# A change to a kernel

A Trainium2 kernel in raw Bass. Each change is traced through the code before it is run; then its result is given, and at the end why.

## The inputs

From the reference program:

~~~python
kernel_name = 'mk_xattn_ffn_d1_seqx_r4_c83f6c'
~~~

The reference program's inputs, by name, type and shape:

~~~text
x: float32 [8, 256, 256]
ctx_1024: float32 [8, 120, 256]
mask_BxS2_bf1: bool [8, 120]
L0_xattn_Wq: float32 [256, 256]
L0_xattn_bq: float32 [256]
L0_xattn_Wkv: float32 [256, 512]
L0_xattn_bkv: float32 [512]
L0_xattn_Wp: float32 [256, 256]
L0_xattn_bp: float32 [256]
L0_ffn_ln1_g: float32 [256]
L0_ffn_ln1_b: float32 [256]
L0_ffn_w1: float32 [1024, 256]
L0_ffn_b1: float32 [1024]
L0_ffn_ln2_g: float32 [1024]
L0_ffn_ln2_b: float32 [1024]
L0_ffn_w2: float32 [256, 1024]
L0_ffn_b2: float32 [256]
~~~

## The kernel

This version passes the check below. Parts that the changes do not touch are left out, as marked.

~~~python
from contextlib import ExitStack
import concourse.bass as bass
from concourse import mybir
ALU = mybir.AluOpType
ACT = mybir.ActivationFunctionType
F32 = mybir.dt.float32
BF16 = mybir.dt.bfloat16
F16 = mybir.dt.float16
I32 = mybir.dt.int32
U8 = mybir.dt.uint8
X = mybir.AxisListType.X
P = 128
LN_EPS = 1e-5
CLIP = 1e-5
ROUND = 1.5 * 2.0 ** 23
SHIFT = 1536.0
MASKED = 2.0 ** 126
RSQRT_MAGIC = 1597463007.0
def xattn_ffn(nc, x, ctxT, mask, maskT, Wq, bqT, Wkv, bkT, bv, Wp, bp, g1, b1n, w1T, b1, g2, b2n, w2T, b2, out):
    B, T, D = x.shape
    S = ctxT.shape[2]
    HID = w1T.shape[1]
    HD = 16
    H = D // HD
    NT = T // P
    NK = D // P
    NH = HID // P
    HPM = P // HD
    CH = 4
    NC = H // CH
    NG = H // 2
    HC = HID // 512
    PARTS = ((0, 0), (0, 1), (0, 2), (1, 0), (1, 1), (2, 0))
    R = len(PARTS)
    QK = R * HD
    VW = HD + 1
    ctx = ExitStack()
    with ctx:
        sb = lambda name, shape, dt=F32: ctx.enter_context(nc.sbuf_tensor(name, shape, dt))
        ps = lambda name: ctx.enter_context(nc.psum_tensor(name, [P, 512], F32))
        sem = lambda name: ctx.enter_context(nc.semaphore(name))
        wq = sb("wq", [P, NK, D])
        wkv = sb("wkv", [P, NK, 2 * D])
        wp = sb("wp", [P, NK, D])
        w1q = sb("w1q", [P, NK, HID], BF16)
        w2q = sb("w2q", [P, NH, D], BF16)
        wraw = sb("wraw", [P, 2, NK * HID])
        wtmp = sb("wtmp", [P, NK * HID])
        wsum = sb("wsum", [P, 2])
        wmean = sb("wmean", [P, 2])
        wscale = sb("wscale", [P, 2])
        wmean127 = sb("wmean127", [P, 2])
# ... lines 53 to 55 left out
        bv_row = sb("bv_row", [P, D])
        bp_row = sb("bp_row", [P, D])
        b2_row = sb("b2_row", [P, D])
        g1_row = sb("g1_row", [P, D])
        b1n_row = sb("b1n_row", [P, D])
        g2_row = sb("g2_row", [P, HID])
        b2n_row = sb("b2n_row", [P, HID])
        b1_f = sb("b1_f", [1, 2, HID])
        b1_part = sb("b1_part", [1, 3, HID], BF16)
        b1s = sb("b1s", [R, HID], BF16)
# ... lines 66 to 72 left out
        ones = sb("ones", [P, P])
        sel = sb("sel", [2 * H, H, S], BF16)
        x_raw = [sb(f"x_raw{p}", [P, NT, D]) for p in range(2)]
        xb = [sb(f"xb{p}", [P, NT, D]) for p in range(2)]
        cT = [sb(f"cT{p}", [P, NK, S]) for p in range(2)]
        xn = sb("xn", [P, NT, D])
# ... lines 79 to 86 left out
        kst = [sb(f"kst{p}", [QK + 1, H, S], BF16) for p in range(2)]
        q_spill = [nc.dram_tensor(f"q_spill{p}", [3, D, T], BF16, kind="Internal").ap() for p in range(2)]
        k_spill = [nc.dram_tensor(f"k_spill{p}", [3, D, S], BF16, kind="Internal").ap() for p in range(2)]
# ... lines 90 to 98 stand in the diff
        pT = sb("pT", [S, H, T])
        rden = sb("rden", [P, NT, H])
        o_sb = sb("o_sb", [P, NT, D])
        oT = sb("oT", [P, NT, NK, P])
        x1 = [sb(f"x1_{p}", [P, NT, D]) for p in range(2)]
# ... lines 104 to 112 stand in the diff
        deq1 = sb("deq1", [P, NT])
        inv1 = sb("inv1", [P, NT])
# ... lines 115 to 122 left out
        negmu = sb("negmu", [P, NT])
        usq = sb("usq", [P, NT])
        var3 = sb("var3", [P, NT])
        rs3 = sb("rs3", [P, NT])
        tmp3 = sb("tmp3", [P, NT])
        nb3 = sb("nb3", [P, NT])
# ... lines 129 to 135 left out
        sc = [ps("ps_sc0"), ps("ps_sc1")]
        pv = ps("pv")
        pg = [ps("pg0"), ps("pg1")]
        pa = ps("pa")
# ... lines 140 to 146 stand in the diff
        s_b1s = sem("s_b1s")
        s_const = sem("s_const")
        s_pset = sem("s_pset")
        s_vset = sem("s_vset")
        s_wabs = sem("s_wabs")
        s_wtot = sem("s_wtot")
# ... lines 153 to 159 stand in the diff
        s_xnT = sem("s_xnT")
        s_q_ps = sem("s_q_ps")
# ... lines 162 to 164 left out
        s_v = sem("s_v")
# ... lines 166 to 168 left out
        s_stok = sem("s_stok")
        s_max = sem("s_max")
        s_mch = sem("s_mch")
        s_mT_ps = sem("s_mT_ps")
        s_mT = sem("s_mT")
# ... lines 174 to 181 left out
        s_x1 = sem("s_x1")
# ... lines 183 to 187 left out
        s_q1b = sem("s_q1b")
        s_g1 = sem("s_g1")
        s_gelu = sem("s_gelu")
        s_mu = sem("s_mu")
# ... lines 192 to 200 left out
        s_deq = sem("s_deq")
        s_y = sem("s_y")
        s_out = sem("s_out")
        def wait(eng, s, value):
# ... lines 205 to 237 stand in the diff
            def load(b, p):
                wait(sp, s_xn, 1 * (b - 1))
                wait(sp, s_xb, 1 * (b - 1))
                sp.dma_start(x_raw[p][:, :, :], x[b].rearrange("(t p) d -> p t d", p=P)).then_inc(s_x[p], 16)
                wait(sp, s_kv_ps, 1 * (b - 1))
                sp.dma_start(cT[p][:, :, :], ctxT[b].rearrange("(k p) s -> p k s", p=P)).then_inc(s_c[p], 16)
            def stack(b, p):
                wait(sp, s_stack[p], NSTACK * 8 * (b - p))
                sp.wait_ge(s_split, 8 * b + 4)
# ... lines 247 to 259 left out
            def store(b):
                for t in range(NT):
                    sp.wait_ge(s_y, NT * b + t + 1)
                    sp.dma_start(out[b, t * P:(t + 1) * P, :], y[:, t, :]).then_inc(s_out, 16)
# ... lines 264 to 305 stand in the diff
            def build(ins, n):
                ins.then_inc(s_const, 1)
# ... lines 308 to 318 left out
            for half in range(2):
                build(nc.gpsimd.affine_select(out=sel[:, :, :], in_=sel[:, :, :], compare_op=ALU.not_equal, fill=1.0,
                                              base=-H * half, pattern=[[-1, H], [0, S]], channel_multiplier=1), 11 + half)
# ... lines 322 to 337 stand in the diff
                nc.gpsimd.tensor_tensor(xb[p][:, :, :], x_raw[p][:, :, :],
                                        bp_row[:, :].rearrange("p (o d) -> p o d", o=1).to_broadcast([P, NT, D]),
                                        ALU.add).then_inc(s_xb, 1)
            def split(b, p):
                wait(pool, s_spill[1 - p], 16 * (b + p))
                c = Chain(pool, s_split, 8, b)
                for s, n, f, rest, parts in ((s_qf, NK, q_f, q_rest, q_part), (s_kf, NK, k_f, k_rest, k_part)):
                    pool.wait_ge(s, n * (b + 1))
                    c.step(nc.gpsimd.tensor_scalar(parts[:, 0], f[:, :, :], 1.0, 0.0, ALU.mult, ALU.add))
                    c.step(nc.gpsimd.tensor_tensor(rest[:, :, :], f[:, :, :], parts[:, 0], ALU.subtract))
                    c.step(nc.gpsimd.tensor_scalar(parts[:, 1], rest[:, :, :], 1.0, 0.0, ALU.mult, ALU.add))
                    c.step(nc.gpsimd.tensor_tensor(parts[:, 2], rest[:, :, :], parts[:, 1], ALU.subtract))
                c.end()
            def scale_parts(b):
                pool.wait_ge(s_q1h, b + 1)
                wait(pool, s_q1T, NT * b)
                c = Chain(pool, s_scale1, 4, b)
                wide = lambda a, n: a.rearrange("p (t o) -> p t o", o=1).to_broadcast([P, NT, n])
                c.step(nc.gpsimd.tensor_scalar(s_part[:, :, 0:3], wide(inv1[:, :], 3), 1.0, 0.0, ALU.mult, ALU.add))
                c.step(nc.gpsimd.tensor_tensor(rest1[:, :], inv1[:, :], s_part[:, :, 0], ALU.subtract))
                c.step(nc.gpsimd.tensor_scalar(s_part[:, :, 3:5], wide(rest1[:, :], 2), 1.0, 0.0, ALU.mult, ALU.add))
# ... lines 359 to 364 stand in the diff
                                        b2_row[:, :].rearrange("p (o d) -> p o d", o=1).to_broadcast([P, NT, D]),
                                        ALU.add).then_inc(s_x1b, 1)
            def gain(b, t):
                pool.wait_ge(s_xh, NT * b + t + 1)
                wait(pool, s_q2h, NT * b)
                nc.gpsimd.tensor_tensor(hh[:, t, :], u[:, t, :], g2_row[:, :], ALU.mult).then_inc(s_gain, 1)
            def quantise(b, t):
                pool.wait_ge(s_hh, 5 * (NT * b + t + 1))
# ... lines 373 to 394 stand in the diff
                act.wait_ge(s_xnT_ps, b + 1)
                nc.scalar.activation(xnT[:, :, :].rearrange("p k t -> p (k t)"), pa[:, :], ACT.Copy).then_inc(s_xnT, 1)
            def queries(b):
                act.wait_ge(s_q_ps, b + 1)
                wait(act, s_split, 8 * b)
                for m in range(NK):
                    nc.scalar.activation(q_f[:, m, :], pa[:, m * T:(m + 1) * T], ACT.Identity,
                                         bias=bq_col[:, m:m + 1], scale=HD ** -0.5).then_inc(s_qf, 1)
            def keys(b):
                act.wait_ge(s_kv_ps, b + 1)
                wait(act, s_split, 8 * b)
                for m in range(NK):
                    nc.scalar.activation(k_f[:, m, :], pb[:, m * S:(m + 1) * S], ACT.Identity,
                                         bias=bk_col[:, m:m + 1]).then_inc(s_kf, 1)
# ... lines 409 to 425 left out
            def gelu(b, t):
                for c in range(HC):
                    act.wait_ge(s_g1, HC * (NT * b + t) + c + 1)
                    if c == 0:
                        wait(act, s_gain, NT * b)
                    nc.scalar.activation(u[:, t, c * 512:(c + 1) * 512], pg[c][:, :], ACT.Gelu,
                                         scale=deq1[:, t:t + 1], accum_out=usum[:, t, c:c + 1]).then_inc(s_gelu, 1)
            def squares(b, t):
                act.wait_ge(s_mu, NT * b + t + 1)
                wait(act, s_usq, NT * b + t)
                nc.scalar.activation(junk[:, :], u[:, t, :], ACT.Square, bias=negmu[:, t:t + 1],
                                     accum_out=usq[:, t:t + 1]).then_inc(s_usq, 1)
            def normalise_hidden(b, t):
# ... lines 439 to 446 stand in the diff
                    for t in range(NT):
# ... lines 448 to 469 stand in the diff
                pe.wait_ge(s_xn, b + 1)
                wait(pe, s_qf, NK * b)
                for t in range(NT):
                    for k in range(NK):
                        last = nc.tensor.transpose(pa[:, k * T + t * P:k * T + (t + 1) * P],
                                                   xn[:, t, k * P:(k + 1) * P], ident[:, :])
                last.then_inc(s_xnT_ps, 1)
            def queries(b):
                pe.wait_ge(s_xnT, b + 1)
                for m in range(NK):
                    for k in range(NK):
                        last = nc.tensor.matmul(pa[:, m * T:(m + 1) * T], wq[:, k, m * P:(m + 1) * P],
                                                xnT[:, k, :], start=(k == 0), stop=(k == NK - 1))
# ... lines 483 to 489 stand in the diff
                                                cT[p][:, k, :], start=(k == 0), stop=(k == NK - 1))
                for k in range(NK):
# ... lines 492 to 502 stand in the diff
                        pe.wait_ge(s_max, NC * NT * b + n - 1)
                    for j in range(CH):
                        last = nc.tensor.matmul(sc[n % 2][:, j * S:(j + 1) * S],
                                                qst[p][:, c * CH + j, t * P:(t + 1) * P], kst[p][:, c * CH + j, :],
                                                start=True, stop=True)
# ... lines 508 to 514 stand in the diff
                                        ident_bf[:, :]).then_inc(s_mT_ps, 1)
            def key_scores(b, p, g):
                if g == 0:
                    pe.wait_ge(s_mT, b + 1)
                if g < 2:
                    pe.wait_ge(s_max, NC * NT * (b + 1) - 1 + g)
                else:
                    pe.wait_ge(s_exp, NG * b + g - 1)
                for j in range(2):
                    h = 2 * g + j
                    dst = sc[g % 2][0:S, j * T:(j + 1) * T]
                    nc.tensor.matmul(dst, kst[p][0:QK, h, :], qst[p][0:QK, h, :], start=True, stop=False)
                    last = nc.tensor.matmul(dst, sel[:, h, :], mT[:, :], start=False, stop=True)
                last.then_inc(s_sT, 1)
            def values(b, p, t, g):
                pe.wait_ge(s_exp, NG * b + g + 1)
                if g == 0:
                    pe.wait_ge(s_v, b + 1)
                    wait(pe, s_o, NT * b + t)
                for h in (2 * g, 2 * g + 1):
                    last = nc.tensor.matmul(pv[:, h * VW:(h + 1) * VW], pT[:, h, t * P:(t + 1) * P], vaug[p][:, h, :],
                                            start=True, stop=True)
# ... lines 537 to 545 stand in the diff
                    last = nc.tensor.transpose(pb[:, k * P:(k + 1) * P], o_sb[:, t, k * P:(k + 1) * P], ident[:, :])
                last.then_inc(s_oT_ps, 1)
                pe.wait_ge(s_oT, NT * b + t + 1)
                for k in range(NK):
                    last = nc.tensor.matmul(pb[:, 256:256 + D], oT[:, t, k, :], wp[:, k, :],
# ... lines 551 to 556 stand in the diff
                    wait(pe, s_q2b, NT * b)
                else:
                    pe.wait_ge(s_q1b, 2 * (NT * b + t))
# ... lines 560 to 565 left out
                for c in range(HC):
                    cols = slice(c * 512, (c + 1) * 512)
                    if t == 0:
                        wait(pe, s_y, NT * b)
                    else:
                        pe.wait_ge(s_gelu, HC * (NT * b + t - 1) + c + 1)
                    for k in range(NK):
                        nc.tensor.matmul(pg[c][:, :], q1b[:, t, k, :], w1q[:, k, cols], start=(k == 0), stop=False)
# ... lines 574 to 579 stand in the diff
                    pe.wait_ge(s_q2b, NT * b + t)
                for k in range(NH):
                    last = nc.tensor.transpose(pf[:, k * P // 2:(k + 1) * P // 2].bitcast(F16),
                                               q2h[:, t, k * P:(k + 1) * P], ident_h[:, :])
                last.then_inc(s_q2T, 1)
                pe.wait_ge(s_q2b, NT * b + t + 1)
                pe.wait_ge(s_gelu, HC * NT * (b + 1))
                for k in range(NH):
# ... lines 588 to 671 stand in the diff
                nc.vector.reciprocal(rden[:, t, :], acc[:, :, HD]).then_inc(s_rden, 1)
                dve.wait_ge(s_rden, NT * b + t + 1)
                nc.vector.tensor_tensor(o_sb[:, t, :].rearrange("p (h d) -> p h d", h=H), acc[:, :, 0:HD],
                                        rden[:, t, :].rearrange("p (h o) -> p h o", o=1).to_broadcast([P, H, HD]),
                                        ALU.mult).then_inc(s_o, 1)
            def first_residual(b, p, t):
                dve.wait_ge(s_wp, NT * b + t + 1)
# ... lines 679 to 696 stand in the diff
                c.step(nc.vector.tensor_reduce(amax1[:, :], h1[:, :, :], X, ALU.max, apply_absolute_value=True))
                c.step(nc.vector.tensor_scalar(amax1[:, :], amax1[:, :], CLIP, None, ALU.max))
                c.step(nc.vector.reciprocal(sc1[:, :], amax1[:, :]))
                c.step(nc.vector.tensor_scalar(sc1[:, :], sc1[:, :], 127.0, None, ALU.mult))
                wait(dve, s_gelu, HC * NT * b)
                c.step(nc.vector.tensor_scalar(deq1[:, :], amax1[:, :], wmean127[:, 0:1], None, ALU.mult))
                wait(dve, s_scale1, 4 * b)
# ... lines 704 to 706 left out
                for t in range(NT):
                    last = nc.vector.tensor_scalar(q1h[:, t, :], h1[:, t, :], sc1[:, t:t + 1], SHIFT,
                                                   ALU.mult, ALU.add)
                last.then_inc(s_q1h, 1)
            def hidden_stats(b):
                for t in range(NT):
                    dve.wait_ge(s_gelu, HC * (NT * b + t + 1))
                    nc.vector.tensor_scalar(negmu[:, t:t + 1], usum[:, t, 0:1], usum[:, t, 1:2], -1.0 / HID,
# ... lines 715 to 726 stand in the diff
                c = Chain(dve, s_hh, 5 * NT, b)
                c.k = 5 * t
                c.step(nc.vector.tensor_tensor(hh[:, t, :], hh[:, t, :], b2n_row[:, :], ALU.add))
                c.step(nc.vector.tensor_reduce(amax2[:, t:t + 1], hh[:, t, :], X, ALU.max, apply_absolute_value=True))
                c.step(nc.vector.tensor_scalar(amax2[:, t:t + 1], amax2[:, t:t + 1], CLIP, None, ALU.max))
                c.step(nc.vector.reciprocal(deq2[:, t:t + 1], amax2[:, t:t + 1]))
                wait(dve, s_q2h, NT * b)
                c.step(nc.vector.tensor_scalar(sc2[:, t:t + 1], deq2[:, t:t + 1], 127.0, None, ALU.mult))
            def second_T(b, t):
                dve.wait_ge(s_q2T, NT * b + t + 1)
                wait(dve, s_g2, NT * b)
                nc.vector.tensor_scalar(q2b[:, t].rearrange("p k t -> p (k t)"), pf[:, :].bitcast(F16), -SHIFT, None,
# ... lines 739 to 804 stand in the diff
    from concourse import mybir as _mybir
# ... lines 806 to 830 left out
~~~

## The check

Each version is built for the chip and then run in the instruction-level simulator with its race detector on. The run must end, and the outputs must be finite and agree with the reference within bounds. A version can fail by a data race, a semaphore race, a deadlock, NaN or inf, wrong values, a read of memory that it has not written, or a refusal by the build. The simulator fills memory that was never written with NaN and refuses most reads of bytes that still belong to an earlier tile.

## Change 1, to the kernel above

~~~diff
--- before.py
+++ after.py
@@ -90,9 +90,9 @@
         vaug = [sb(f"vaug{p}", [S, H, VW]) for p in range(2)]
         st1 = sb("st1", [P, NT, 6])
         mv1 = sb("mv1", [P, NT, 2])
-        var1 = sb("var1", [P, NT])
-        rs1 = sb("rs1", [P, NT])
-        tmp1 = sb("tmp1", [P, NT])
+        var12 = sb("var12", [P, 2 * NT])
+        rs12 = sb("rs12", [P, 2 * NT])
+        tmp12 = sb("tmp12", [P, 2 * NT])
         negm = sb("negm", [P, NT, H])
         m_part = sb("m_part", [P, NT, 2 * H], BF16)
         mT = sb("mT", [2 * H, T], BF16)
@@ -104,9 +104,6 @@
         x1b = sb("x1b", [P, NT, D])
         st2 = sb("st2", [P, NT, 6])
         mv2 = sb("mv2", [P, NT, 2])
-        var2 = sb("var2", [P, NT])
-        rs2 = sb("rs2", [P, NT])
-        tmp2 = sb("tmp2", [P, NT])
         h1 = sb("h1", [P, NT, D])
         amax1 = sb("amax1", [P, NT])
         sc1 = sb("sc1", [P, NT])
@@ -140,7 +137,9 @@
         pb = ps("pb")
         pf = ps("pf")
         s_wproj = sem("s_wproj")
-        s_rows = sem("s_rows")
+        s_attn_rows = sem("s_attn_rows")
+        s_ffn_rows = sem("s_ffn_rows")
+        s_wp_in = sem("s_wp_in")
         s_wraw = [sem("s_w1raw"), sem("s_w2raw")]
         s_mask = sem("s_mask")
         s_b1 = sem("s_b1")
@@ -153,7 +152,9 @@
         s_wqt = sem("s_wqt")
         s_x = [sem("s_x_p0"), sem("s_x_p1")]
         s_c = [sem("s_c_p0"), sem("s_c_p1")]
-        s_ln1 = sem("s_ln1")
+        s_st1 = sem("s_st1")
+        s_st2 = sem("s_st2")
+        s_rs = sem("s_rs")
         s_xn = sem("s_xn")
         s_xb = sem("s_xb")
         s_xnT_ps = sem("s_xnT_ps")
@@ -205,33 +206,36 @@
             if not isinstance(value, int) or value > 0:
                 eng.wait_ge(s, value)
         class Chain:
-            def __init__(self, eng, s, per, b):
-                self.eng, self.s, self.per, self.b, self.k = eng, s, per, b, 0
-            def step(self, ins):
+            def __init__(self, eng, s, per, b, k=0):
+                self.eng, self.s, self.per, self.b, self.k = eng, s, per, b, k
+            def done(self):
+                wait(self.eng, self.s, self.per * self.b + self.k)
+            def count(self, ins):
                 ins.then_inc(self.s, 1)
                 self.k += 1
-                self.eng.wait_ge(self.s, self.per * self.b + self.k)
+            def step(self, ins):
+                self.count(ins)
+                self.done()
             def end(self):
                 assert self.k == self.per, (self.k, self.per)
-        def rsqrt(c, v, yv, t):
-            c.step(nc.vector.tensor_scalar(t.bitcast(I32), v.bitcast(I32), 1, None, ALU.logical_shift_right))
-            c.step(nc.vector.tensor_scalar(yv.bitcast(I32), t.bitcast(I32), -1.0, RSQRT_MAGIC, ALU.mult, ALU.add))
-            for _ in range(3):
-                c.step(nc.vector.scalar_tensor_tensor(t, yv, -0.5, v, ALU.mult, ALU.mult))
-                c.step(nc.vector.tensor_tensor(t, t, yv, ALU.mult))
-                c.step(nc.vector.scalar_tensor_tensor(yv, t, 1.5, yv, ALU.add, ALU.mult))
+        def rsqrt_step(k, v, yv, t):
+            if k == 0:
+                return nc.vector.tensor_scalar(t.bitcast(I32), v.bitcast(I32), 1, None, ALU.logical_shift_right)
+            if k == 1:
+                return nc.vector.tensor_scalar(yv.bitcast(I32), t.bitcast(I32), -1.0, RSQRT_MAGIC, ALU.mult, ALU.add)
+            if k % 3 == 2:
+                return nc.vector.scalar_tensor_tensor(t, yv, -0.5, v, ALU.mult, ALU.mult)
+            if k % 3 == 0:
+                return nc.vector.tensor_tensor(t, t, yv, ALU.mult)
+            return nc.vector.scalar_tensor_tensor(yv, t, 1.5, yv, ALU.add, ALU.mult)
         RSQRT = 11
         LN3 = 1 + RSQRT + 1
-        FRONT = 5 + RSQRT + NT + 8
+        STATS = 2 * NT + 1
+        FRONT = NT + 8
         NSTACK = 1 + 2 * R
-        def steps(engine, prologue, step):
-            step(-1, 0, prep=True)
-            step(0, 1, prep=True, att=True)
-            for i in range(1, B - 1, 2):
-                step(i, 0, prep=True, att=True, feed=True)
-                step(i + 1, 1, prep=True, att=True, feed=True)
-            step(B - 1, 0, att=True, feed=True)
-            step(B, 1, feed=True)
+        def steps(step):
+            for i in range(-1, B + 2):
+                step(i, (i + 1) % 2, prep=i + 1 < B, att=0 <= i < B, expand=0 <= i - 1 < B, reduce=0 <= i - 2)
         block = ctx.enter_context(nc.Block())
         @block.sync
         def _(sp):
@@ -264,42 +268,36 @@
             load(0, 0)
             sp.dma_start(wq[:, :, :], Wq.rearrange("(k p) n -> p k n", p=P)).then_inc(s_wproj, 16)
             sp.dma_start(bq_raw[:, :], bqT).then_inc(s_wproj, 16)
+            sp.dma_start(wkv[:, :, :], Wkv.rearrange("(k p) n -> p k n", p=P)).then_inc(s_wproj, 16)
             sp.dma_start(bk_col[:, :], bkT).then_inc(s_wproj, 16)
-            sp.dma_start(wkv[:, :, :], Wkv.rearrange("(k p) n -> p k n", p=P)).then_inc(s_wproj, 16)
             sp.dma_start(mask_row_u8[:, :], mask.rearrange("b s -> (b s)").rearrange("(o n) -> o n", o=1)).then_inc(s_mask, 16)
             sp.dma_start(mask_col_u8[:, :], maskT).then_inc(s_mask, 16)
-            for row, src in ((bv_row, bv), (bp_row, bp), (b2_row, b2), (g1_row, g1), (b1n_row, b1n)):
-                sp.dma_start(row[:, :], src.rearrange("(o n) -> o n", o=1).to_broadcast([P, D])).then_inc(s_rows, 16)
-            for row, src in ((g2_row, g2), (b2n_row, b2n)):
-                sp.dma_start(row[:, :], src.rearrange("(o n) -> o n", o=1).to_broadcast([P, HID])).then_inc(s_rows, 16)
-            sp.dma_start(b1_f[:, 0, :], b1.rearrange("(o n) -> o n", o=1)).then_inc(s_b1, 16)
-            sp.dma_start(wraw[:, 0, :].rearrange("p (k n) -> p k n", k=NK),
-                         w1T.rearrange("(k p) n -> p k n", p=P)).then_inc(s_wraw[0], 16)
-            sp.dma_start(wraw[:, 1, :].rearrange("p (k n) -> p k n", k=NH),
-                         w2T.rearrange("(k p) n -> p k n", p=P)).then_inc(s_wraw[1], 16)
-            sp.dma_start(wp[:, :, :], Wp.rearrange("(k p) n -> p k n", p=P)).then_inc(s_rows, 16)
-            sp.wait_ge(s_pset, 5)
-            for r, (_, j) in enumerate(PARTS):
-                sp.dma_start(b1s[r:r + 1, :], b1_part[0:1, j, :]).then_inc(s_b1s, 16)
-            def step(i, p, prep=False, att=False, feed=False):
+            for row, src in ((bv_row, bv), (bp_row, bp)):
+                sp.dma_start(row[:, :], src.rearrange("(o n) -> o n", o=1).to_broadcast([P, D])).then_inc(s_attn_rows, 16)
+            load(1, 1)
+            def step(i, p, prep, att, expand, reduce):
+                if prep and i > -1 and i + 2 < B:
+                    load(i + 2, 1 - p)
                 if prep:
                     stack(i + 1, p)
-                if feed:
-                    store(i - 1)
-            load(1, 1)
-            step(-1, 0, prep=True)
-            load(2, 0)
-            step(0, 1, prep=True)
-            for i in range(1, B - 3, 2):
-                load(i + 2, 1)
-                step(i, 0, prep=True, feed=True)
-                load(i + 3, 0)
-                step(i + 1, 1, prep=True, feed=True)
-            load(B - 1, 1)
-            step(B - 3, 0, prep=True, feed=True)
-            step(B - 2, 1, prep=True, feed=True)
-            step(B - 1, 0, feed=True)
-            step(B, 1, feed=True)
+                if i == -1:
+                    feed_forward_weights()
+                if reduce:
+                    store(i - 2)
+            def feed_forward_weights():
+                sp.dma_start(wp[:, :, :], Wp.rearrange("(k p) n -> p k n", p=P)).then_inc(s_wp_in, 16)
+                sp.dma_start(wraw[:, 0, :].rearrange("p (k n) -> p k n", k=NK),
+                             w1T.rearrange("(k p) n -> p k n", p=P)).then_inc(s_wraw[0], 16)
+                sp.dma_start(wraw[:, 1, :].rearrange("p (k n) -> p k n", k=NH),
+                             w2T.rearrange("(k p) n -> p k n", p=P)).then_inc(s_wraw[1], 16)
+                sp.dma_start(b1_f[:, 0, :], b1.rearrange("(o n) -> o n", o=1)).then_inc(s_b1, 16)
+                for row, src in ((g1_row, g1), (b1n_row, b1n), (b2_row, b2), (g2_row, g2), (b2n_row, b2n)):
+                    n = row.shape[1]
+                    sp.dma_start(row[:, :], src.rearrange("(o n) -> o n", o=1).to_broadcast([P, n])).then_inc(s_ffn_rows, 16)
+                sp.wait_ge(s_pset, 5)
+                for r, (_, j) in enumerate(PARTS):
+                    sp.dma_start(b1s[r:r + 1, :], b1_part[0:1, j, :]).then_inc(s_b1s, 16)
+            steps(step)
             sp.wait_ge(s_out, 16 * B * NT)
         @block.gpsimd
         def _(pool):
@@ -322,16 +320,16 @@
             pool.wait_ge(s_mask, 32)
             build(nc.gpsimd.tensor_scalar(mask_row[:, :], mask_row_u8[:, :], MASKED, -MASKED, ALU.mult, ALU.add), 13)
             build(nc.gpsimd.tensor_scalar(mask_col[:, :], mask_col_u8[:, :], MASKED, -MASKED, ALU.mult, ALU.add), 14)
-            pool.wait_ge(s_b1, 16)
-            def part(k, ins):
-                ins.then_inc(s_pset, 1)
-                pool.wait_ge(s_pset, k)
-            part(1, nc.gpsimd.tensor_scalar(b1_part[:, 0, :], b1_f[:, 0, :], 1.0, 0.0, ALU.mult, ALU.add))
-            part(2, nc.gpsimd.tensor_tensor(b1_f[:, 1, :], b1_f[:, 0, :], b1_part[:, 0, :], ALU.subtract))
-            part(3, nc.gpsimd.tensor_scalar(b1_part[:, 1, :], b1_f[:, 1, :], 1.0, 0.0, ALU.mult, ALU.add))
-            part(4, nc.gpsimd.tensor_tensor(b1_f[:, 0, :], b1_f[:, 1, :], b1_part[:, 1, :], ALU.subtract))
-            part(5, nc.gpsimd.tensor_scalar(b1_part[:, 2, :], b1_f[:, 0, :], 1.0, 0.0, ALU.mult, ALU.add))
-            pool.wait_ge(s_rows, 16 * 8)
+            def b1_parts():
+                def part(k, ins):
+                    ins.then_inc(s_pset, 1)
+                    pool.wait_ge(s_pset, k)
+                pool.wait_ge(s_b1, 16)
+                part(1, nc.gpsimd.tensor_scalar(b1_part[:, 0, :], b1_f[:, 0, :], 1.0, 0.0, ALU.mult, ALU.add))
+                part(2, nc.gpsimd.tensor_tensor(b1_f[:, 1, :], b1_f[:, 0, :], b1_part[:, 0, :], ALU.subtract))
+                part(3, nc.gpsimd.tensor_scalar(b1_part[:, 1, :], b1_f[:, 1, :], 1.0, 0.0, ALU.mult, ALU.add))
+                part(4, nc.gpsimd.tensor_tensor(b1_f[:, 0, :], b1_f[:, 1, :], b1_part[:, 1, :], ALU.subtract))
+                part(5, nc.gpsimd.tensor_scalar(b1_part[:, 2, :], b1_f[:, 0, :], 1.0, 0.0, ALU.mult, ALU.add))
             def residual_input(b, p):
                 pool.wait_ge(s_x[p], 8 * (b + 2 - p))
                 wait(pool, s_x1, NT * (b - 1))
@@ -359,6 +357,7 @@
                 c.step(nc.gpsimd.tensor_tensor(s_part[:, :, 5], rest1[:, :], s_part[:, :, 3], ALU.subtract))
                 c.end()
             def second_residual(b, p):
+                pool.wait_ge(s_ffn_rows, 80)
                 pool.wait_ge(s_x1, NT * (b + 1))
                 wait(pool, s_y, NT * b)
                 nc.gpsimd.tensor_tensor(x1b[:, :, :], x1[p][:, :, :],
@@ -373,22 +372,25 @@
                 wait(pool, s_q2T, NT * b)
                 nc.gpsimd.tensor_scalar(q2h[:, t, :], hh[:, t, :], sc2[:, t:t + 1], SHIFT, ALU.mult, ALU.add
                                         ).then_inc(s_q2h, 1)
-            def step(i, p, prep=False, att=False, feed=False):
-                if feed:
-                    scale_parts(i - 1)
-                    second_residual(i - 1, p)
+            def step(i, p, prep, att, expand, reduce):
+                if reduce:
+                    quantise(i - 2, 0)
                 if prep:
                     residual_input(i + 1, p)
-                    if not feed:
-                        split(i + 1, p)
-                if feed:
+                if reduce:
+                    quantise(i - 2, 1)
+                if expand:
+                    scale_parts(i - 1)
+                if prep:
+                    split(i + 1, p)
+                if i == -1:
+                    b1_parts()
+                if expand:
+                    second_residual(i - 1, p)
                     gain(i - 1, 0)
                     gain(i - 1, 1)
-                    if prep:
-                        split(i + 1, p)
-                    quantise(i - 1, 0)
-                    quantise(i - 1, 1)
-            steps(pool, None, step)
+            pool.wait_ge(s_attn_rows, 32)
+            steps(step)
         @block.scalar
         def _(act):
             def normalised_T(b):
@@ -439,8 +441,12 @@
                 act.wait_ge(s_ln3, LN3 * (b + 1))
                 nc.scalar.activation(u[:, t, :], u[:, t, :], ACT.Identity, scale=rs3[:, t:t + 1],
                                      bias=nb3[:, t:t + 1]).then_inc(s_xh, 1)
-            def step(i, p, prep=False, att=False, feed=False):
-                if feed:
+            def step(i, p, prep, att, expand, reduce):
+                if prep:
+                    normalised_T(i + 1)
+                    queries(i + 1)
+                    keys(i + 1)
+                if expand:
                     for t in range(NT):
                         first_T(i - 1, t)
                         gelu(i - 1, t)
@@ -448,22 +454,18 @@
                         squares(i - 1, t)
                 if att:
                     maxima_T(i)
-                if prep:
-                    normalised_T(i + 1)
-                    queries(i + 1)
-                    keys(i + 1)
                 for g in range(NG):
                     if att:
                         exponentials(i, g)
-                    if feed and g in (1, 3):
-                        normalise_hidden(i - 1, (g - 1) // 2)
+                    if expand and g in (3, 5):
+                        normalise_hidden(i - 1, (g - 3) // 2)
                 if att:
                     for t in range(NT):
                         output_T(i, t)
             act.wait_ge(s_vset, 1)
             act.wait_ge(s_wproj, 64)
             act.wait_ge(s_const, 14)
-            steps(act, None, step)
+            steps(step)
         @block.tensor
         def _(pe):
             def transposes_x(b):
@@ -483,7 +485,7 @@
                 last.then_inc(s_q_ps, 1)
             def keys_values(b, p):
                 pe.wait_ge(s_c[p], 8 * (b + 2 - p))
-                wait(pe, s_mT, b)
+                wait(pe, s_x1, NT * (b - 1))
                 for m in range(NK):
                     for k in range(NK):
                         last = nc.tensor.matmul(pb[:, m * S:(m + 1) * S], wkv[:, k, m * P:(m + 1) * P],
@@ -492,11 +494,11 @@
                     last = nc.tensor.matmul(pb[0:S, 256:256 + D], cT[p][:, k, :], wkv[:, k, D:2 * D],
                                             start=(k == 0), stop=(k == NK - 1))
                 last.then_inc(s_kv_ps, 1)
-            def token_scores(b, p, t):
-                if t == 0:
+            def token_scores(b, p, first, until):
+                if first == 0:
                     pe.wait_ge(s_stack[p], NSTACK * 8 * (b + 2 - p))
-                for c in range(NC):
-                    n = NC * t + c
+                for n in range(first, until):
+                    t, c = divmod(n, NC)
                     if n < 2:
                         wait(pe, s_exp, NG * b - 1 + n)
                     else:
@@ -508,7 +510,7 @@
                     last.then_inc(s_stok, 1)
             def transposes_max(b):
                 wait(pe, s_x1, NT * b)
-                pe.wait_ge(s_v, b + 1)
+                pe.wait_ge(s_v, min(b + 2, B))
                 for t in range(NT):
                     pe.wait_ge(s_mch, 2 * (NT * b + t + 1))
                     nc.tensor.transpose(pb[0:2 * H, t * P // 2:(t + 1) * P // 2].bitcast(BF16), m_part[:, t, :],
@@ -537,9 +539,8 @@
                 if g == NG - 1:
                     last.then_inc(s_pv, 1)
             def project(b, t, prep):
+                pe.wait_ge(s_wp_in, 16)
                 pe.wait_ge(s_o, NT * b + t + 1)
-                if t == 0 and prep:
-                    pe.wait_ge(s_v, b + 2)
                 if t > 0:
                     pe.wait_ge(s_x1, NT * b + t)
                 for k in range(NK):
@@ -551,6 +552,8 @@
                                             start=(k == 0), stop=(k == NK - 1))
                 last.then_inc(s_wp, 1)
             def first_product(b, t):
+                pe.wait_ge(s_wqt, 1)
+                pe.wait_ge(s_b1s, 16 * R)
                 pe.wait_ge(s_q1h, b + 1)
                 pe.wait_ge(s_scale1, 4 * (b + 1))
                 if t == 0:
@@ -574,6 +577,7 @@
                     nc.tensor.matmul(pg[c][:, :], sTb[:, t, :], b1s[:, cols], start=False, stop=True).then_inc(s_g1, 1)
             def second_product(b, t):
                 pe.wait_ge(s_q2h, NT * b + t + 1)
+                pe.wait_ge(s_wqt, 2)
                 if t == 0:
                     pe.wait_ge(s_q1b, 2 * NT * (b + 1))
                 else:
@@ -588,84 +592,96 @@
                     last = nc.tensor.matmul(pg[t][:, 0:D], q2b[:, t, k, :], w2q[:, k, :],
                                             start=(k == 0), stop=(k == NH - 1))
                 last.then_inc(s_g2, 1)
-            def step(i, p, prep=False, att=False, feed=False):
-                if feed:
-                    first = isinstance(i, int)
+            def weight_totals():
+                pe.wait_ge(s_wabs, 2)
+                nc.tensor.matmul(pf[:, 0:2], ones[:, :], wsum[:, :], start=True, stop=True).then_inc(s_wtot, 1)
+            def step(i, p, prep, att, expand, reduce):
                 if att:
-                    token_scores(i, 1 - p, 0)
-                if feed:
-                    first_product(i - 1, 0)
+                    token_scores(i, 1 - p, 0, 2)
+                if reduce:
+                    second_product(i - 2, 0)
                 if att:
-                    token_scores(i, 1 - p, 1)
-                if feed:
-                    first_product(i - 1, 1)
-                if att:
-                    transposes_max(i)
+                    token_scores(i, 1 - p, 2, 6)
                 if prep:
                     transposes_x(i + 1)
                     queries(i + 1)
                     keys_values(i + 1, p)
+                if reduce:
+                    second_product(i - 2, 1)
+                if expand:
+                    first_product(i - 1, 0)
+                    first_product(i - 1, 1)
                 if att:
+                    token_scores(i, 1 - p, 6, 8)
+                    transposes_max(i)
                     for g in range(NG):
                         key_scores(i, 1 - p, g)
                         if g >= 2:
                             values(i, 1 - p, 0, g - 2)
                     values(i, 1 - p, 0, NG - 2)
                     values(i, 1 - p, 0, NG - 1)
-                if feed:
-                    second_product(i - 1, 0)
-                if att:
                     for g in range(NG):
                         values(i, 1 - p, 1, g)
                     project(i, 0, prep)
-                if feed:
-                    second_product(i - 1, 1)
-                if att:
                     project(i, 1, prep)
+                if i == -1:
+                    weight_totals()
             pe.wait_ge(s_const, 12)
-            pe.wait_ge(s_wabs, 2)
-            nc.tensor.matmul(pf[:, 0:2], ones[:, :], wsum[:, :], start=True, stop=True).then_inc(s_wtot, 1)
             pe.wait_ge(s_wproj, 64)
-            pe.wait_ge(s_rows, 16 * 8)
-            pe.wait_ge(s_wqt, 2)
-            pe.wait_ge(s_b1s, 16 * R)
-            steps(pe, None, step)
+            steps(step)
         @block.vector
         def _(dve):
+            def statistics(b, src, st, mv, s, cols, mul, add):
+                c = Chain(dve, s, STATS, b)
+                for t in range(NT):
+                    c.count(nc.vector.bn_stats(st[:, t, :], src[:, t, :]))
+                for t in range(NT):
+                    wait(dve, s, STATS * b + t + 1)
+                    c.count(nc.vector.bn_aggr(mv[:, t, :], st[:, t, :]))
+                c.done()
+                c.count(nc.vector.tensor_scalar(var12[:, cols], mv[:, :, 1], mul, add, ALU.mult, ALU.add))
+                c.end()
+            def roots_and_maxima(i, prep, att, expand):
+                cols = slice(0 if prep else NT, 2 * NT if expand else NT)
+                c = Chain(dve, s_rs, RSQRT, i + 1)
+                if prep:
+                    dve.wait_ge(s_st1, STATS * (i + 2))
+                if expand:
+                    dve.wait_ge(s_st2, STATS * i)
+                for k in range(RSQRT):
+                    c.done()
+                    c.count(rsqrt_step(k, var12[:, cols], rs12[:, cols], tmp12[:, cols]))
+                    if att and k % 3 == 1:
+                        maximum(i, k // 3)
+                c.done()
             def normalise(b, p):
-                dve.wait_ge(s_x[p], 8 * (b + 2 - p))
                 wait(dve, s_xnT_ps, b)
-                c = Chain(dve, s_ln1, 5 + RSQRT, b)
                 for t in range(NT):
-                    c.step(nc.vector.bn_stats(st1[:, t, :], x_raw[p][:, t, :]))
-                for t in range(NT):
-                    c.step(nc.vector.bn_aggr(mv1[:, t, :], st1[:, t, :]))
-                c.step(nc.vector.tensor_scalar(var1[:, :], mv1[:, :, 1], LN_EPS, None, ALU.add))
-                rsqrt(c, var1[:, :], rs1[:, :], tmp1[:, :])
-                c.end()
-                for t in range(NT):
-                    last = nc.vector.tensor_scalar(xn[:, t, :], x_raw[p][:, t, :], mv1[:, t, 0:1], rs1[:, t:t + 1],
+                    last = nc.vector.tensor_scalar(xn[:, t, :], x_raw[p][:, t, :], mv1[:, t, 0:1], rs12[:, t:t + 1],
                                                    ALU.subtract, ALU.mult)
                 last.then_inc(s_xn, 1)
             def values_bias(b, p):
                 dve.wait_ge(s_kv_ps, b + 1)
                 dve.wait_ge(s_kf, NK * (b + 1))
                 wait(dve, s_pv, NT * (b - 1))
+                dve.wait_ge(s_attn_rows, 32)
                 nc.vector.tensor_tensor(vaug[p][:, :, 0:HD],
                                         pb[0:S, 256:256 + D].rearrange("s (h d) -> s h d", h=H),
                                         bv_row[0:S, :].rearrange("s (h d) -> s h d", h=H), ALU.add).then_inc(s_v, 1)
-            def maxima(b, t):
+            def maximum(b, n):
+                t, c = divmod(n, NC)
+                if c == 0:
+                    wait(dve, s_mch, 2 * (NT * b + t - 1))
+                dve.wait_ge(s_stok, NC * NT * b + n + 1)
+                nc.vector.tensor_reduce(negm[:, t, c * CH:(c + 1) * CH],
+                                        sc[c % 2][:, 0:CH * S].rearrange("p (h s) -> p h s", h=CH), X, ALU.max,
+                                        negate=True).then_inc(s_max, 1)
+            def split_maxima(b, t):
                 wait(dve, s_mT_ps, NT * b)
-                for c in range(NC):
-                    dve.wait_ge(s_stok, NC * (NT * b + t) + c + 1)
-                    nc.vector.tensor_reduce(negm[:, t, c * CH:(c + 1) * CH],
-                                            sc[c % 2][:, 0:CH * S].rearrange("p (h s) -> p h s", h=CH), X, ALU.max,
-                                            negate=True).then_inc(s_max, 1)
                 dve.wait_ge(s_max, NC * (NT * b + t + 1))
-                c = Chain(dve, s_mch, 2 * NT, b)
-                c.k = 2 * t
+                c = Chain(dve, s_mch, 2 * NT, b, 2 * t)
                 c.step(nc.vector.tensor_copy(m_part[:, t, 0:H], negm[:, t, :]))
-                c.step(nc.vector.tensor_tensor(m_part[:, t, H:2 * H], negm[:, t, :], m_part[:, t, 0:H], ALU.subtract))
+                c.count(nc.vector.tensor_tensor(m_part[:, t, H:2 * H], negm[:, t, :], m_part[:, t, 0:H], ALU.subtract))
             def attention_output(b, t):
                 dve.wait_ge(s_pv, NT * b + t + 1)
                 acc = pv[:, 0:H * VW].rearrange("p (h v) -> p h v", h=H)
@@ -679,18 +695,12 @@
                 dve.wait_ge(s_xb, b + 1)
                 nc.vector.tensor_tensor(x1[p][:, t, :], pb[:, 256:256 + D], xb[p][:, t, :], ALU.add).then_inc(s_x1, 1)
             def front(b, p):
-                dve.wait_ge(s_x1, NT * (b + 1))
                 c = Chain(dve, s_front, FRONT, b)
                 for t in range(NT):
-                    c.step(nc.vector.bn_stats(st2[:, t, :], x1[p][:, t, :]))
-                for t in range(NT):
-                    c.step(nc.vector.bn_aggr(mv2[:, t, :], st2[:, t, :]))
-                c.step(nc.vector.tensor_scalar(var2[:, :], mv2[:, :, 1], 1.0 + LN_EPS, LN_EPS * LN_EPS,
-                                               ALU.mult, ALU.add))
-                rsqrt(c, var2[:, :], rs2[:, :], tmp2[:, :])
-                for t in range(NT):
-                    c.step(nc.vector.tensor_scalar(h1[:, t, :], x1[p][:, t, :], mv2[:, t, 0:1], rs2[:, t:t + 1],
-                                                   ALU.subtract, ALU.mult))
+                    c.count(nc.vector.tensor_scalar(h1[:, t, :], x1[p][:, t, :], mv2[:, t, 0:1],
+                                                    rs12[:, NT + t:NT + t + 1], ALU.subtract, ALU.mult))
+                c.done()
+                dve.wait_ge(s_ffn_rows, 80)
                 row = lambda r: r[:, :].rearrange("p (o d) -> p o d", o=1).to_broadcast([P, NT, D])
                 c.step(nc.vector.tensor_tensor(h1[:, :, :], h1[:, :, :], row(g1_row), ALU.mult))
                 c.step(nc.vector.tensor_tensor(h1[:, :, :], h1[:, :, :], row(b1n_row), ALU.add))
@@ -715,12 +725,12 @@
                                             ALU.add, ALU.mult).then_inc(s_mu, 1)
             def hidden_scale(b):
                 dve.wait_ge(s_usq, NT * (b + 1))
-                dve.wait_ge(s_mu, NT * (b + 1))
                 wait(dve, s_xh, NT * b)
                 c = Chain(dve, s_ln3, LN3, b)
                 c.step(nc.vector.tensor_scalar(var3[:, :], usq[:, :], 1.0 / HID, LN_EPS, ALU.mult, ALU.add))
-                rsqrt(c, var3[:, :], rs3[:, :], tmp3[:, :])
-                c.step(nc.vector.tensor_tensor(nb3[:, :], negmu[:, :], rs3[:, :], ALU.mult))
+                for k in range(RSQRT):
+                    c.step(rsqrt_step(k, var3[:, :], rs3[:, :], tmp3[:, :]))
+                c.count(nc.vector.tensor_tensor(nb3[:, :], negmu[:, :], rs3[:, :], ALU.mult))
                 c.end()
             def hidden(b, t):
                 dve.wait_ge(s_gain, NT * b + t + 1)
@@ -739,66 +749,78 @@
                                         ALU.add).then_inc(s_q2b, 1)
             def second_residual(b, t):
                 nc.vector.tensor_scalar(amax2[:, t:t + 1], amax2[:, t:t + 1], wmean127[:, 1:2], None, ALU.mult
-                                        ).then_inc(s_deq2, 1)
-                dve.wait_ge(s_deq2, NT * b + t + 1)
+                                        ).then_inc(s_deq, 1)
+                dve.wait_ge(s_deq, NT * b + t + 1)
                 dve.wait_ge(s_g2, NT * b + t + 1)
                 dve.wait_ge(s_x1b, b + 1)
                 wait(dve, s_out, 16 * NT * b)
                 nc.vector.scalar_tensor_tensor(y[:, t, :], pg[t][:, 0:D], amax2[:, t:t + 1], x1b[:, t, :],
                                                ALU.mult, ALU.add).then_inc(s_y, 1)
-            def step(i, p, prep=False, att=False, feed=False):
-                if feed:
-                    front(i - 1, p)
-                if att:
-                    maxima(i, 0)
-                    maxima(i, 1)
-                if feed:
-                    hidden_stats(i - 1)
+            def step(i, p, prep, att, expand, reduce):
+                if reduce:
+                    hidden(i - 2, 0)
+                if prep:
+                    dve.wait_ge(s_x[p], 8 * (i + 1 + 2 - p))
+                    statistics(i + 1, x_raw[p], st1, mv1, s_st1, slice(0, NT), 1.0, LN_EPS)
+                if reduce:
+                    hidden(i - 2, 1)
+                if expand:
+                    dve.wait_ge(s_x1, NT * i)
+                    statistics(i - 1, x1[p], st2, mv2, s_st2, slice(NT, 2 * NT), 1.0 + LN_EPS, LN_EPS * LN_EPS)
+                if reduce:
+                    second_T(i - 2, 0)
+                if prep or expand:
+                    roots_and_maxima(i, prep, att, expand)
+                if att and not (prep or expand):
+                    for n in range(NC):
+                        maximum(i, n)
                 if prep:
                     normalise(i + 1, p)
-                if feed:
-                    hidden_scale(i - 1)
+                if expand:
+                    front(i - 1, p)
+                if reduce:
+                    second_T(i - 2, 1)
+                    second_residual(i - 2, 0)
+                    second_residual(i - 2, 1)
                 if prep:
                     values_bias(i + 1, p)
-                if feed:
-                    hidden(i - 1, 0)
+                if att:
+                    for n in range(NC, NC * NT):
+                        maximum(i, n)
+                    split_maxima(i, 0)
+                    split_maxima(i, 1)
+                if expand:
+                    hidden_stats(i - 1)
+                    hidden_scale(i - 1)
                 if att:
                     attention_output(i, 0)
-                if feed:
-                    second_T(i - 1, 0)
-                    hidden(i - 1, 1)
-                    second_residual(i - 1, 0)
-                if att:
                     attention_output(i, 1)
                     first_residual(i, 1 - p, 0)
-                if feed:
-                    second_T(i - 1, 1)
-                    second_residual(i - 1, 1)
-                if att:
                     first_residual(i, 1 - p, 1)
-            s_deq2 = s_deq
+                if i == -1:
+                    ternary_weights()
+            def ternary_weights():
+                for n in range(2):
+                    dve.wait_ge(s_wraw[n], 16)
+                    nc.vector.tensor_reduce(wsum[:, n:n + 1], wraw[:, n, :], X, ALU.add,
+                                            apply_absolute_value=True).then_inc(s_wabs, 1)
+                def link(k, ins):
+                    ins.then_inc(s_vset, 1)
+                    dve.wait_ge(s_vset, k)
+                dve.wait_ge(s_wtot, 1)
+                link(2, nc.vector.tensor_scalar(wmean[:, :], pf[:, 0:2], 1.0 / (D * HID), CLIP, ALU.mult, ALU.max))
+                link(3, nc.vector.reciprocal(wscale[:, :], wmean[:, :]))
+                link(4, nc.vector.tensor_scalar(wmean127[:, :], wmean[:, :], 1.0 / 127.0, None, ALU.mult))
+                for n, dst in ((0, w1q), (1, w2q)):
+                    link(5 + 2 * n, nc.vector.tensor_scalar(wtmp[:, :], wraw[:, n, :], wscale[:, n:n + 1], 1.0,
+                                                            ALU.mult, ALU.min))
+                    link(6 + 2 * n, nc.vector.tensor_scalar(wtmp[:, :], wtmp[:, :], -1.0, ROUND, ALU.max, ALU.add))
+                    nc.vector.tensor_scalar(dst[:, :, :].rearrange("p k n -> p (k n)"), wtmp[:, :], -ROUND, None,
+                                            ALU.add).then_inc(s_wqt, 1)
+                    dve.wait_ge(s_wqt, n + 1)
             dve.wait_ge(s_wproj, 64)
             nc.vector.tensor_scalar(bq_col[:, :], bq_raw[:, :], HD ** -0.5, None, ALU.mult).then_inc(s_vset, 1)
-            for n in range(2):
-                dve.wait_ge(s_wraw[n], 16)
-                nc.vector.tensor_reduce(wsum[:, n:n + 1], wraw[:, n, :], X, ALU.add,
-                                        apply_absolute_value=True).then_inc(s_wabs, 1)
-            def link(k, ins):
-                ins.then_inc(s_vset, 1)
-                dve.wait_ge(s_vset, k)
-            dve.wait_ge(s_wtot, 1)
-            link(2, nc.vector.tensor_scalar(wmean[:, :], pf[:, 0:2], 1.0 / (D * HID), CLIP, ALU.mult, ALU.max))
-            link(3, nc.vector.reciprocal(wscale[:, :], wmean[:, :]))
-            link(4, nc.vector.tensor_scalar(wmean127[:, :], wmean[:, :], 1.0 / 127.0, None, ALU.mult))
-            for n, dst in ((0, w1q), (1, w2q)):
-                link(5 + 2 * n, nc.vector.tensor_scalar(wtmp[:, :], wraw[:, n, :], wscale[:, n:n + 1], 1.0,
-                                                        ALU.mult, ALU.min))
-                link(6 + 2 * n, nc.vector.tensor_scalar(wtmp[:, :], wtmp[:, :], -1.0, ROUND, ALU.max, ALU.add))
-                nc.vector.tensor_scalar(dst[:, :, :].rearrange("p k n -> p (k n)"), wtmp[:, :], -ROUND, None,
-                                        ALU.add).then_inc(s_wqt, 1)
-                dve.wait_ge(s_wqt, n + 1)
-            dve.wait_ge(s_rows, 16 * 8)
-            steps(dve, None, step)
+            steps(step)
 def kernel(**inputs):
     import numpy as _np
     import concourse.bacc as _bacc
~~~

### Trace

1. Hunks in order.
- Buffers: `var1/rs1/tmp1` and `var2/rs2/tmp2` become `var12/rs12/tmp12`, [P, 2*NT]; SBUF is level.
- Semaphores: `s_rows` splits into `s_attn_rows`, `s_ffn_rows`, `s_wp_in`; `s_ln1` goes, `s_st1`, `s_st2`, `s_rs` come.
- `Chain` gains `done`/`count`; `rsqrt` becomes `rsqrt_step`; `FRONT` shrinks; `steps` runs i = -1..B+1 with `expand` (batch i-1) and `reduce` (batch i-2).
- SP: loads inside `step`, feed-forward weights after `stack(0)`.
- Pool: `b1_parts` in step -1, reordered step, row waits.
- ACT: prep work first, `normalise_hidden` at g = 3, 5.
- PE: token scores split 0-2, 2-6, 6-8; `keys_values` and `transposes_max` change waits on `pb`; weight waits move into the products.
- DVE: statistics, a joint root chain interleaved with maxima, `split_maxima`, dropped waits in `front` and `hidden_scale`, weights after step -1.

2. Shapes. `pa[:, :]` with `m * T` and 512 columns fits NT=2, T=256, NK=2, D=256, H=16, NC=4, NG=8. Token-score index n runs 0..7.

3. Counts. STATS = 2*2+1 = 5: two `bn_stats`, two `bn_aggr`, one scalar. RSQRT = 11: k = 0, 1, then (2,3,4), (5,6,7), (8,9,10), residues 2, 0, 1 as coded. FRONT = 10: two `h1` writes, seven printed steps and one in an omitted line; the old constant held the same 8 after the `h1` writes. Interleaved maxima come at k = 1, 4, 7, 10, n = 0..3.

4. Does `s_rs` stay in step with `Chain(dve, s_rs, RSQRT, i + 1)`? Steps -1..B each have prep or expand, so the bases are 0, 11, 22 without gaps; step B+1 has neither. Waits `STATS * (i + 2)` for batch i+1 and `STATS * i` for batch i-1 match bases 5*(i+1) and 5*(i-1) plus 5. Step -1 uses columns 0:2, step 1 0:4, step B 2:4, so no unwritten column is read.

5. Same-engine hazards on DVE, since the Trainium skill says the DRAIN does not make a read-after-write safe. Each root step begins with `c.done()`; the last `c.done()` covers `rs12` for `normalise` and `front`. `bn_aggr` t waits 5b+t+1, and the variance waits both. `front` issues two `h1` by `count`, then `c.done()` before the gain. `split_maxima` steps the copy before the subtract reads it.

6. Can the next batch overwrite `mv1` or `rs12` while `normalise` reads them? `values_bias` waits `s_kv_ps`, which follows PE's wait on `s_xn`, so DVE has seen that normalise before the next statistics. The `mv2` readers are closed by `front`'s `c.done()`.

7. Dropped `s_mu` wait in `hidden_scale`: `nb3` reads `negmu`. `s_usq >= NT*(b+1)` comes from ACT squares, each behind `act.wait_ge(s_mu, ...)`. Order survives. The final unwaited `nb3` is read by ACT behind `s_ln3 >= LN3*(b+1)`; the next chain waits `s_xh`, which implies it. `negm` reuse: t=0 waits 2*(2b-1), exactly when batch b-1, t=0 ended; t=1 waits 4b.

8. Bank `pb`. `keys_values(i+1)` waits `s_x1 >= NT*i`, so `first_residual(i-1, 1)` has read. ACT reads keys, then DVE reads values after `s_kf`. `transposes_max(i)` waits `s_v >= min(i+2, B)`: batch i+1's read is over, or at the last batch B suffices. `project` loses its `s_v` wait, but it follows `transposes_max` and `key_scores`' wait on `s_mT`. No overlap remains.

9. Banks `pg` and `pf`. `second_product(i-2)` waits `s_gelu >= HC*NT*(i-1)`, met in step i-1. `first_product(i-1)` at t=0 waits `s_y >= NT*(i-1)`, so both residual reads are done, and `s_q2b >= NT*(i-1)` for `pf`. `second_product` at t=0 waits `s_q1b` for its own batch. `weight_totals` writes `pf` and DVE reads it at `link(2)`; `first_product(0)` comes after `s_wqt >= 1`.

10. Banks `sc`: score n >= 2 waits `s_max >= 8b+n-1`, maximum n-2 finished, the same bank's previous reader. n = 0, 1 wait the previous batch's exponentials.

11. Deadlock in middle step i? DVE: `hidden(i-2,0)`, statistics, `hidden(i-2,1)`, statistics, `second_T(i-2,0)`, roots with maxima 0-3. PE issues scores 0, 1, then `second_product(i-2,0)`: transposes need pool `quantise(i-2,0)`, which needs `hidden(i-2,0)`; then q2b from `second_T`. Scores 2-5 need maxima 0-3. `normalise(i+1)` feeds PE transposes, ACT `normalised_T`, queries and keys, all first in ACT's step. DVE `front(i-1)` needs nothing from later in the step. `second_T(i-2,1)` waits `second_product(i-2,1)`, after `keys_values`; pool's second quantise waits only `residual_input`, with `s_x1 >= NT*i` from the previous step.

12. Continue: `first_product(i-1)` gets `s_scale1` from pool after `s_q1h`, and `s_y` from DVE. Pool then sits in `split(i+1)` on ACT's keys, already runnable. Scores 6, 7 need maxima 4, 5, which follow `values_bias`; their scores were issued earlier. `hidden_stats` waits gelu, whose products precede score 6. ACT squares wait `s_mu`, then `maxima_T` proceeds. `attention_output(i,1)` needs `values` t=1, issued before `project(i,0)`. No cycle.

13. Edges. Step -1: SP stacks batch 0, sends weights, waits `s_pset` 5; pool reaches `b1_parts` after `split(0)`; DVE and PE reach weights after `values_bias(0)` and `keys_values(0)`. Step 0 loads batch 2 into half 0 after `s_xn`, `s_xb`, `s_kv_ps` >= 1. Step B+1: pool, PE, DVE reduce batch B-1; SP stores it.

14. Weights and rows: 2 rows = 32, waited by pool and `values_bias`; 5 rows = 80, waited by `front` and pool `second_residual` before `gain`; `hidden`'s `b2n_row` follows `front`. `wp`, `w1q`, `b1s`, `w2q` are each waited on PE. `wproj` still totals 64.

15. Cross-step buffers. `x1[p]` is rewritten at the end of step i+1 after `s_x1b >= i`, so pool's read of batch i-1 is over. `x1b` is rewritten after `s_y`. `hh` is rewritten by `gain(i-1)` after `quantise(i-2)` on pool and `s_q2h`; `u` waits `s_gain`. Bodies of `stack`, `exponentials` and `maxima_T` are left out, so their waits on `qst`, `pT` and `mT` stay unseen.

16. Weighing: no fault is met. The riskiest access is PE writing `pb` in `transposes_max` after next-batch keys were placed there; `pe.wait_ge(s_v, min(b + 2, B))` closes it. The reordered queues admit an order. The forecast is a pass, with residual doubt from omitted lines.

Verdict before the run: it passes the check (chance of passing: 85 in 100).

### Result

The version passed the check.

## Why change 1 passed

A near version deadlocked:

~~~text
DeadlockException: Deadlock detected!
simulate(): machine quiescent with 50 timeline(s) still parked — deadlock:
  core 0 I-106: parked on SemWait { wait: SyncWait { sync_type: semaphore, id: 131, ant_name: Some("s_split"), wait_mode: sem_ge_imm, wait_value: Some(16), wait_reg: None }, receive_overhead_ns: 0 }
  core 0 I-1259: parked on SemWait { wait: SyncWait { sync_type: semaphore, id: 140, ant_name: Some("s_mT"), wait_mode: sem_ge_imm, wait_value: Some(1), wait_reg: None }, receive_overhead_ns: 29 }
[cut]
~~~

From that version to this one:

~~~diff
--- before.py
+++ after.py
@@ -486,5 +486,5 @@
             def keys_values(b, p):
                 pe.wait_ge(s_c[p], 8 * (b + 2 - p))
-                wait(pe, s_mT, b)
+                wait(pe, s_x1, NT * (b - 1))
                 for m in range(NK):
                     for k in range(NK):
@@ -511,5 +511,5 @@
             def transposes_max(b):
                 wait(pe, s_x1, NT * b)
-                pe.wait_ge(s_v, b + 1)
+                pe.wait_ge(s_v, min(b + 2, B))
                 for t in range(NT):
                     pe.wait_ge(s_mch, 2 * (NT * b + t + 1))
@@ -542,6 +542,4 @@
                 pe.wait_ge(s_wp_in, 16)
                 pe.wait_ge(s_o, NT * b + t + 1)
-                if t == 0 and prep:
-                    pe.wait_ge(s_v, b + 2)
                 if t > 0:
                     pe.wait_ge(s_x1, NT * b + t)
@@ -582,5 +580,5 @@
                 pe.wait_ge(s_wqt, 2)
                 if t == 0:
-                    pe.wait_ge(s_q1b, 2 * NT * min(b + 2, B))
+                    pe.wait_ge(s_q1b, 2 * NT * (b + 1))
                 else:
                     pe.wait_ge(s_q2b, NT * b + t)
@@ -590,5 +588,5 @@
                 last.then_inc(s_q2T, 1)
                 pe.wait_ge(s_q2b, NT * b + t + 1)
-                pe.wait_ge(s_gelu, HC * NT * min(b + 2, B))
+                pe.wait_ge(s_gelu, HC * NT * (b + 1))
                 for k in range(NH):
                     last = nc.tensor.matmul(pg[t][:, 0:D], q2b[:, t, k, :], w2q[:, k, :],
@@ -785,4 +783,6 @@
                     second_residual(i - 2, 0)
                     second_residual(i - 2, 1)
+                if prep:
+                    values_bias(i + 1, p)
                 if att:
                     for n in range(NC, NC * NT):
@@ -790,6 +790,4 @@
                     split_maxima(i, 0)
                     split_maxima(i, 1)
-                if prep:
-                    values_bias(i + 1, p)
                 if expand:
                     hidden_stats(i - 1)
~~~

On PE, `keys_values(i + 1, p)` now stands before `transposes_max(i)`, so the use of `pb` had to be ordered anew. Two lines keep it right. `wait(pe, s_x1, NT * (b - 1))`, with b = i+1, asks for NT*i, which the previous step's `first_residual` supplied. `pe.wait_ge(s_v, min(b + 2, B))` then holds `transposes_max` until the next batch's values, and through `s_kf` its keys, have been read from `pb`.

The near version had `wait(pe, s_mT, b)` in `keys_values`. In step 0 that is `s_mT` >= 1 for batch 1. ACT raises it only after `transposes_max(0)`, later in the same PE order. This matches I-1259. `key_scores(0)` also waits `s_mT` >= 1, but it stands behind `keys_values(1)` on PE's queue, so PE stops at `keys_values(1)` first. I-106, stuck on `s_split` >= 16, fits the batch-1 keys that are then missing.

Its waits on `s_q1b` and `s_gelu` with `min(b + 2, B)` would have blocked `second_product(0, 0)` in step 2: 2*2*2 = 8 on `s_q1b` needs `first_product(1)`, which follows it on PE (not run, given B of at least 2).

The rule comes from the code: a queue must not wait for a count that its own later instruction leads to.

The trace in hindsight. The forecast was right. Step 8 decided it, with the order traced in steps 11 and 12: it gives `s_x1 >= NT*i` and `min(i+2, B)` correctly. Step 11 has one false phrase: "pool's second quantise waits only `residual_input`". `quantise` also has `pool.wait_ge(s_hh, 5 * (NT * b + t + 1))`, which for batch i-2, t = 1 is 10*(i-1), and a wait on `s_q2T`. The conclusion stands, because DVE issues `hidden(i-2,1)` without needing later PE work. Step 3 rested on a left-out line for the eighth `front` step (five chain steps after two row steps are printed), and step 15 left `exponentials`, `maxima_T` and all of `stack` but its first two waits unseen. The pass settles those doubts for this run in the simulator, not for a chip.

To carry over. When a software pipeline's steps are reordered on one engine's queue, check every kept wait for a count that only a later instruction of that same queue can lead to, and check that the new wait still covers the last reader of the shared PSUM bank.
